# A change to a kernel

A Trainium2 kernel in raw Bass. Each change is traced through the code before it is run; then its result is given, and at the end why.

## The inputs

From the reference program:

~~~python
kernel_name = 'mk_adj_resnorm_d2_adj_r2_2051e1'
_drawn_inputs = setup_inputs
def setup_inputs(seed: int=0):
    np.random.seed(seed)
    _w = jnp.asarray
    def _rec_inputs():
        import jax
        import jax.numpy as jnp
        _gk = jax.random.key(seed)
        x = -0.000929 + 1 * jax.random.normal(jax.random.fold_in(_gk, 1), (8192, 64), jnp.float32)
        _a = jax.random.bernoulli(jax.random.fold_in(_gk, 2), 0.000976562, (8192, 8192))
        _a = jnp.logical_or(_a, jnp.swapaxes(_a, -1, -2))
        _a = jnp.logical_or(_a, jnp.eye(8192, dtype=bool))
        _af = _a.astype(jnp.float32)
        _af = _af * jax.random.uniform(jax.random.fold_in(_gk, 3), (8192, 8192), jnp.float32, 0.05, 0.0423436)
        adj = _af
        return (x, adj)
    x, adj = _rec_inputs()
    def _L0_gnn_setup():
        import jax, jax.numpy as jnp
        import numpy as np
        N, F_IN, F_OUT, K = (8192, 64, 64, 3)
        key = jax.random.key(seed)
        k1, k2, k3, k4 = jax.random.split(key, 4)
        x = jax.random.normal(k1, (N, F_IN), dtype=jnp.float32)
        L_tilde = jax.random.normal(k2, (N, N), dtype=jnp.float32) / np.float32(np.sqrt(N))
        stdv = 1.0 / np.sqrt(F_OUT)
        weights = jax.random.uniform(k3, (K + 1, F_IN, F_OUT), dtype=jnp.float32, minval=-stdv, maxval=stdv)
        bias = jax.random.uniform(k4, (F_OUT,), dtype=jnp.float32, minval=-stdv, maxval=stdv)
        return {'x': x, 'L_tilde': L_tilde, 'weights': weights, 'bias': bias}
    _L0_gnn_all = _L0_gnn_setup()
    _L0_gnn_in = {k: v for k, v in _L0_gnn_all.items() if k in ('weights', 'bias')}
    del _L0_gnn_all
    def _L1_gnn_setup():
        import jax, jax.numpy as jnp
        import numpy as np
        N = 5000
        DIM = 64
        F_CONST = 1.0
        B_CONST = 0.1
        R_CONST = 0.01
        key = jax.random.key(seed)
        k1, k2 = jax.random.split(key)
        t = jnp.zeros((1,), dtype=jnp.float32)
        x = jax.random.uniform(k1, (N, DIM), dtype=jnp.float32)
        A = jax.random.uniform(k2, (N, N), dtype=jnp.float32)
        return {'t': t, 'x': x, 'A': A}
    _L1_gnn_all = _L1_gnn_setup()
    _L1_gnn_in = {k: v for k, v in _L1_gnn_all.items() if k in ('t',)}
    del _L1_gnn_all
    return {'x': x, 'adj': adj, 'L0_gnn_weights': _L0_gnn_in['weights'], 'L0_gnn_bias': _L0_gnn_in['bias'], 'L1_gnn_t': _L1_gnn_in['t']}
def setup_inputs(seed=0):
    import zlib
    import numpy as np
    out = dict(_drawn_inputs(seed))
    spreads = {}
    factors = {}
    for name, (base, spread) in spreads.items():
        noise = np.random.default_rng([zlib.crc32(name.encode()), seed]).standard_normal(out[name].shape)
        drawn = base * np.exp(spread * noise) if base else spread * noise
        out[name] = jnp.asarray(drawn.astype(out[name].dtype))
    for name, factor in factors.items():
        out[name] = (out[name] * factor).astype(out[name].dtype)
    return out
~~~

## The kernel

This version passes the check below. Lines that stand in the diff are not repeated here, as marked.

~~~python
from contextlib import ExitStack
import concourse.bass as bass
from concourse import mybir
P = 128
ALU = mybir.AluOpType
F32 = mybir.dt.float32
F32R = mybir.dt.float32r
# ... lines 8 to 14 stand in the diff
NOW = (0, 1, 0, 1)
DIAGONAL = (DOWN, DOWN3)
class Row:
# ... lines 18 to 50 stand in the diff
    yield from range(first)
    with eng.Fori(first, row.n) as k:
        yield k
def at(k, position):
    return isinstance(k, int) and k == position
def column(row, k, nb):
    if row.sweep == DOWN:
        return (row.r + 1 + k) % nb
    if row.sweep == UP2:
        return (nb - 1) - k
    if row.sweep == DOWN3:
        return k
    return row.r + 1 + k
class Count:
    def __init__(self, eng, name, top, start=0):
        self.eng, self.top = eng, top
        self.reg = eng.alloc_register(name)
        eng.reg_mov(self.reg, start)
    def value(self):
        return self.eng.snap(self.reg, min_val=0, max_val=self.top)
    def add(self, by=1):
        self.eng.reg_add(self.reg, self.reg, by)
def chebyshev_program(nc: bass.Bass, a_blocks, x_rows, x_cols, weights, bias, out):
    nb, _, _, _, wide = a_blocks.shape
    tiles = wide // P
    half = tiles // 2
    feat = x_cols.shape[0]
    off_diagonal = nb * (nb - 1)
    assert feat == 64 and wide == 512 and (off_diagonal // 2) % SLOTS == 0
    many = 4 * nb * nb * tiles
    with ExitStack() as ctx:
        def sb(name, shape, dtype=F32):
            return ctx.enter_context(nc.sbuf_tensor(name, shape, dtype))
        def psum(name, shape):
            return ctx.enter_context(nc.psum_tensor(name, shape, F32))
        def sem(name):
            return ctx.enter_context(nc.semaphore(name))
        a_ring = sb("a_ring", [P, SLOTS, tiles * wide])
        a_diag = sb("a_diag", [P, 2, tiles * wide])
        a_high = sb("a_high", [P, 2, tiles * wide], F32R)
        a_low = sb("a_low", [P, 2, tiles * wide], F32R)
        operand = sb("operand", [P, nb, tiles, 2, 2, feat], F32R)
        staged = sb("staged", [P, tiles, 2, 2 * feat], F32R)
        cols = sb("cols", [P, nb, wide])
        natural = sb("natural", [P, nb, tiles, feat])
# ... lines 96 to 105 stand in the diff
        s_const = sem("s_const")
        s_ident = sem("s_ident")
        s_opinit = sem("s_opinit")
        s_slot = [sem(f"s_slot{i}") for i in range(SLOTS)]
        s_landed = sem("s_landed")
        s_diag = sem("s_diag")
        s_high = sem("s_high")
        s_low = sem("s_low")
        s_high_d = sem("s_high_d")
        s_low_d = sem("s_low_d")
        s_staged_a = sem("s_staged_a")
        s_staged_p = sem("s_staged_p")
        s_tile = sem("s_tile")
        s_zeroed = sem("s_zeroed")
        s_turnin = sem("s_turnin")
        s_turned = sem("s_turned")
        s_result = sem("s_result")
        s_bank = sem("s_bank")
# ... lines 124 to 129 stand in the diff
            quads = Count(sp, "quads", many)
            former = Count(sp, "former", many)
            row_at, col_at, edge = (sp.alloc_register(name) for name in ("row_at", "col_at", "edge"))
            sp.reg_mov(row_at, 0)
            sp.reg_mov(col_at, 1)
            def step(sweep):
                if sweep == DOWN:
                    sp.reg_add(col_at, col_at, 1)
                    sp.reg_alu(col_at, col_at, nb, op=ALU.mod)
                    sp.reg_alu(edge, col_at, row_at, op=ALU.is_equal)
                    sp.reg_add(row_at, row_at, edge)
                    sp.reg_add(col_at, col_at, edge)
                    sp.reg_add(col_at, col_at, edge)
                    sp.reg_alu(col_at, col_at, nb, op=ALU.mod)
                elif sweep == UP2:
                    sp.reg_alu(col_at, col_at, 1, op=ALU.subtract)
                    sp.reg_alu(edge, col_at, row_at, op=ALU.is_equal)
                    sp.reg_alu(row_at, row_at, edge, op=ALU.subtract)
                    sp.reg_alu(row_at, row_at, 0, op=ALU.max)
                    sp.reg_alu(edge, edge, nb, op=ALU.mult)
                    sp.reg_alu(col_at, col_at, edge, op=ALU.max)
                    sp.reg_alu(col_at, col_at, nb - 1, op=ALU.min)
                elif sweep == DOWN3:
                    sp.reg_add(col_at, col_at, 1)
                    sp.reg_alu(edge, col_at, row_at, op=ALU.is_equal)
                    sp.reg_add(row_at, row_at, edge)
                    sp.reg_alu(edge, edge, -nb, op=ALU.mult)
                    sp.reg_add(col_at, col_at, edge)
                    sp.reg_alu(col_at, col_at, 0, op=ALU.max)
                else:
                    sp.reg_add(col_at, col_at, 1)
                    sp.reg_alu(edge, col_at, nb, op=ALU.is_equal)
                    sp.reg_add(row_at, row_at, edge)
                    sp.reg_alu(col_at, col_at, nb, op=ALU.mod)
                    sp.reg_alu(edge, edge, row_at, op=ALU.mult)
                    sp.reg_add(col_at, col_at, edge)
                    sp.reg_alu(edge, edge, 1, op=ALU.min)
                    sp.reg_add(col_at, col_at, edge)
            def quad(sweep, first=False):
                q, f = quads.value(), former.value()
                for s in range(SLOTS):
                    if not first or s == SLOTS - 1:
                        oldest = (s + 1) % SLOTS
                        sp.wait_ge(s_slot[oldest], 16 * (q if oldest else q + 1))
                        sp.sem_inc(s_landed, 1)
                    if not first:
                        sp.wait_ge(s_low, f * (SLOTS * 2) + (s + 1) * 2)
                    r = sp.snap(row_at, min_val=0, max_val=nb - 1)
                    c = sp.snap(col_at, min_val=0, max_val=nb - 1)
                    sp.dma_start(a_ring[:, s, :],
                                 a_blocks[r, c].rearrange("p t i -> p (t i)")).then_inc(s_slot[s], 16)
                    step(sweep)
                quads.add()
                if not first:
                    former.add()
            quad(DOWN, first=True)
            with sp.Fori(1, off_diagonal // SLOTS) as _q:
                quad(DOWN)
            triangle = off_diagonal // 2 // SLOTS
            for sweep, start in ((UP2, (nb - 2, nb - 1)), (DOWN3, (1, 0)), (LAST, (0, 1))):
                sp.reg_mov(row_at, start[0])
                sp.reg_mov(col_at, start[1])
                with sp.Fori(0, triangle) as _q:
                    quad(sweep)
            for s in range(1, SLOTS):
                sp.wait_ge(s_slot[s], 16 * (off_diagonal // SLOTS + 3 * triangle))
                sp.sem_inc(s_landed, 1)
            sp.wait_ge(s_out, 16 * nb)
        @block.scalar
        def _(act):
            def load_diagonal(r, place):
                act.dma_start(a_diag[:, place, :], a_blocks[r, r].rearrange("p t i -> p (t i)")
                              ).then_inc(s_diag, 16)
            for c in range(4):
                part = slice(c * nb // 4, (c + 1) * nb // 4)
                act.dma_start(natural[:, part], x_rows[:, part]).then_inc(s_x[c], 16)
            act.dma_start(cols[feat:P], x_cols.rearrange("f (b i) -> f b i", i=wide)).then_inc(s_const, 16)
# ... lines 207 to 213 stand in the diff
            act.dma_start(turn_w[feat:P, 2, 0:feat], weights[2]).then_inc(s_const, 16)
            total = Count(act, "total", many)
            ring = Count(act, "ring", many)
            slot_no = Count(act, "slot_no", SLOTS - 1)
            diag = Count(act, "diag", many)
            loads = Count(act, "loads", many)
            closed = Count(act, "closed", many)
            norms = Count(act, "norms", many)
            freed = Count(act, "freed", many)
            tile_freed = Count(act, "tile_freed", many)
            col_at = act.alloc_register("col_at")
            handled = [0]
            def round_block(source, ready, done):
                high = a_high[:, total.value() % 2, :]
                for g in range(2):
                    if handled[0] >= 2:
                        act.wait_ge(s_tile, freed.value() + (g + 1) * half)
                    if g == 0:
                        act.wait_ge(*ready())
                    part = slice(g * half * wide, (g + 1) * half * wide)
# ... lines 234 to 247 stand in the diff
                handled[0] += 1
            def diagonal_block(first):
                if first:
                    loads.add()
# ... lines 252 to 274 stand in the diff
                        act.wait_ge(s_opinit, 1)
# ... lines 276 to 327 stand in the diff
            for row in rows(pool, nb):
                for k in blocks(pool, row):
                    if at(k, row.use_at) and row.before:
                        sweep, before = row.before
                        closed.add()
# ... lines 333 to 350 stand in the diff
            ring = Count(pe, "ring", many)
# ... lines 352 to 358 stand in the diff
                y = count.value()
                for t in range(tiles):
                    if t % half == 0:
                        pe.wait_ge(split, y * 2 + (t // half + 1))
                    pe.wait_ge(s_staged_a if t < half else s_staged_p, x * half + (t % half + 1))
# ... lines 364 to 381 stand in the diff
                bank, bank_before = number % 2, (number + 1) % 2
                if row.before:
                    pe.wait_ge(s_bank, banks.value())
                    banks.add()
                for k in blocks(pe, row):
# ... lines 387 to 398 stand in the diff
                row_no.add()
            turn(LAST, 4 * nb)
        @block.vector
        def _(dve):
            nc.vector.memset(operand[:, :, :, :, 1, :].bitcast(F32), 0.0)
            for c in range(4):
                part = slice(c * nb // 4, (c + 1) * nb // 4)
                dve.wait_ge(s_x[c], 16)
                nc.vector.tensor_copy(operand[:, part, :, 0, 0, :], natural[:, part])
                dve.drain()
                last = nc.vector.tensor_tensor(operand[:, part, :, 1, 0, :], natural[:, part],
                                               operand[:, part, :, 0, 0, :], ALU.subtract)
            last.then_inc(s_opinit, 1)
            dve.sem_inc(s_bank, 1)
            total = Count(dve, "total", many)
            ring = Count(dve, "ring", many)
            slot_no = Count(dve, "slot_no", SLOTS - 1)
            diag = Count(dve, "diag", many)
            loads = Count(dve, "loads", many)
            row_no = Count(dve, "row_no", many)
            norms = Count(dve, "norms", many)
            halves = (slice(0, feat), slice(feat, P))
            def split_block(source, count, ready, done):
                x, y = total.value(), count.value()
                for g in range(2):
                    part = slice(g * half * wide, (g + 1) * half * wide)
                    dve.wait_ge(ready, y * 2 + (g + 1))
                    nc.vector.tensor_tensor(a_low[:, x % 2, part], source[:, part],
# ... lines 427 to 451 stand in the diff
                mine, other = halves[now], halves[1 - now]
                if sweep in DIAGONAL:
                    nc.vector.tensor_copy(turn_in[other], cols[other, r])
# ... lines 455 to 460 stand in the diff
                    nc.vector.scalar_tensor_tensor(out=turn_in[mine], in0=acc[mine, bank], scalar=2.0,
                                                   in1=cols[mine, r], op0=ALU.mult, op1=ALU.add
                                                   ).then_inc(s_turnin, 1)
            def store_operand(r, side, value):
                nc.vector.tensor_copy(operand[:, r, :, 0, side, :], value)
# ... lines 466 to 504 stand in the diff
                if sweep in (DOWN, UP2):
                    nc.vector.scalar_tensor_tensor(out=cols[other, r], in0=acc[other, bank], scalar=2.0,
                                                   in1=cols[other, r], op0=ALU.mult, op1=ALU.subtract)
                    nc.vector.tensor_copy(cols[mine, r], turn_in[mine]).then_inc(s_bank, 1)
                elif sweep == DOWN3:
                    nc.vector.tensor_copy(cols[other, r], acc[other, bank]).then_inc(s_bank, 1)
                else:
                    dve.sem_inc(s_bank, 1)
            for row in rows(dve, nb):
                number = row_no.value()
                bank_before = (number + 1) % 2
                blocks_before = total.value()
                multiplied = blocks_before
                for k in blocks(dve, row):
                    if at(k, row.turn_at) and row.before:
                        sweep, before = row.before
                        dve.drain()
                        if sweep in (UP2, LAST) and at(before, nb - 1):
                            dve.wait_ge(s_zeroed, 1)
                        else:
                            dve.wait_ge(s_tile, blocks_before * tiles)
# ... lines 526 to 531 stand in the diff
                            nc.vector.tensor_copy(operand[:, row.r, :, :, 1, :],
                                                  zero[:].rearrange("p (t a f) -> p t a f", a=2, f=feat))
                            dve.drain()
                        store_result(sweep, before, number)
                        if sweep in DIAGONAL:
                            place = (loads.value() + 1) % 2
                            split_block(a_diag[:, place, :], diag, s_high_d, s_low_d)
                            multiplied = total.value()
                    if at(row.n, 0):
                        break
                    split_block(a_ring[:, slot_no.value(), :], ring, s_high, s_low)
                    slot_no.add()
                    dve.reg_alu(slot_no.reg, slot_no.reg, SLOTS, op=ALU.mod)
                if row.diagonal:
                    loads.add()
                    place = (loads.value() + 1) % 2
                    split_block(a_diag[:, place, :], diag, s_high_d, s_low_d)
                if row.before:
                    if row.before[0] in DIAGONAL:
                        dve.wait_ge(s_tile, multiplied * tiles)
                    keep_sums(*row.before, bank_before)
                row_no.add()
# ... lines 554 to 559 stand in the diff
    import concourse.bacc as bacc
    from concourse.bass_utils import run_bass_kernel_spmd
    n, feat = x.shape
    wide = 512
    nb, tiles = n // wide, wide // P
    adj, x = np.asarray(adj), np.asarray(x)
    a_blocks = np.ascontiguousarray(
        adj.reshape(nb, wide, nb, tiles, P).transpose(0, 2, 4, 3, 1))
    x_rows = np.ascontiguousarray(x.reshape(nb, tiles, P, feat).transpose(2, 0, 1, 3))
    arrays = {"a_blocks": a_blocks, "x_rows": x_rows, "x_cols": np.ascontiguousarray(x.T),
              "weights": np.ascontiguousarray(L0_gnn_weights), "bias": np.ascontiguousarray(L0_gnn_bias)}
    nc = bacc.Bacc("TRN2", target_bir_lowering=False, num_devices=1)
    args = [nc.dram_tensor(k, v.shape, F32, kind="ExternalInput").ap() for k, v in arrays.items()]
    out = nc.dram_tensor("out", (nb, P, tiles, feat), F32, kind="ExternalOutput").ap()
    chebyshev_program(nc, *args, out)
    result = run_bass_kernel_spmd(nc, [arrays], core_ids=[0])
    got = result.results[0]["out"]
    return np.ascontiguousarray(got.transpose(0, 2, 1, 3).reshape(n, feat))
~~~

## The check

Each version is built for the chip and then run in the instruction-level simulator with its race detector on. The run must end, and the outputs must be finite and agree with the reference within bounds. A version can fail by a data race, a semaphore race, a deadlock, NaN or inf, wrong values, a read of memory that it has not written, or a refusal by the build. The simulator fills memory that was never written with NaN and refuses most reads of bytes that still belong to an earlier tile.

## Change 1, to the kernel above

~~~diff
--- before.py
+++ after.py
@@ -8,7 +8,8 @@
 ACT = mybir.ActivationFunctionType
 AX_X = mybir.AxisListType.X
 SLOTS = 4
-CUT = 6
+CUT = (0, 6, 8, 9)
+TURN, USE = 2, (4, 4, 6, 7)
 EPS = 1e-5
 F_CONST, B_CONST, R_CONST = 1.0, 0.1, 0.01
 DOWN, UP2, DOWN3, LAST = range(4)
@@ -18,33 +19,34 @@
     def __init__(self, sweep, r, n, before):
         self.sweep, self.r, self.n, self.before = sweep, r, n, before
         self.diagonal = sweep in DIAGONAL
-        latest = max(0, (n if isinstance(n, int) else CUT) - 1)
-        self.turn_at = min(2, latest)
-        self.use_at = min(4, latest)
+        latest = max(0, (n if isinstance(n, int) else CUT[sweep]) - 1)
+        use = USE[before[0]] if before else 0
+        self.turn_at, self.use_at = min(TURN, latest), min(use, latest)
+        self.work_at = tuple(min(k, latest) for k in range(4, use))
 def rows(eng, nb):
     yield Row(DOWN, 0, nb - 1, None)
     with eng.Fori(1, nb) as r:
         yield Row(DOWN, r, nb - 1, (DOWN, r - 1))
     before = (DOWN, nb - 1)
-    for n in range(CUT):
+    for n in range(CUT[UP2]):
         yield Row(UP2, nb - 1 - n, n, before)
         before = (UP2, nb - 1 - n)
-    with eng.Fori(CUT, nb) as n:
+    with eng.Fori(CUT[UP2], nb) as n:
         yield Row(UP2, (nb - 1) - n, n, (UP2, nb - n))
     before = (UP2, 0)
-    for n in range(CUT):
+    for n in range(CUT[DOWN3]):
         yield Row(DOWN3, n, n, before)
         before = (DOWN3, n)
-    with eng.Fori(CUT, nb - 1) as n:
+    with eng.Fori(CUT[DOWN3], nb - 1) as n:
         yield Row(DOWN3, n, n, (DOWN3, n - 1))
     yield Row(DOWN3, nb - 1, nb - 1, (DOWN3, nb - 2))
     yield Row(LAST, 0, nb - 1, (DOWN3, nb - 1))
-    with eng.Fori(1, nb - CUT) as r:
+    with eng.Fori(1, nb - CUT[LAST]) as r:
         yield Row(LAST, r, (nb - 1) - r, (LAST, r - 1))
-    for n in range(CUT - 1, -1, -1):
+    for n in range(CUT[LAST] - 1, -1, -1):
         yield Row(LAST, nb - 1 - n, n, (LAST, nb - 2 - n))
 def blocks(eng, row):
-    first = row.use_at + 1
+    first = max(2, row.use_at + 1)
     if isinstance(row.n, int) and row.n <= first:
         yield from range(max(1, row.n))
         return
@@ -96,10 +98,11 @@
         turn_in = sb("turn_in", [P, wide])
         zero = sb("zero", [P, wide])
         bias_all = sb("bias_all", [P, feat])
-        turn_w = sb("turn_w", [P, 3, P])
+        turn_w = sb("turn_w", [P, 4, P])
         h = sb("h", [P, tiles, feat])
         sq = sb("sq", [P, tiles, feat])
         stat = sb("stat", [P, 2, tiles])
+        eps = sb("eps", [P, 1])
         acc = psum("acc", [P, 2, wide])
         turned = psum("turned", [P, tiles, P])
         s_x = [sem(f"s_x{c}") for c in range(4)]
@@ -124,6 +127,12 @@
         s_var = sem("s_var")
         s_std = sem("s_std")
         s_out = sem("s_out")
+        def staging(sweep, col, t):
+            if sweep == LAST:
+                return (staged[:, t, 0].rearrange("p (a f) -> p a f", a=2),
+                        operand[:, col, t, :, NOW[LAST], :])
+            return (staged[:, t].rearrange("p a f -> p (a f)"),
+                    operand[:, col, t].rearrange("p a s f -> p (a s f)"))
         block = ctx.enter_context(nc.Block())
         @block.sync
         def _(sp):
@@ -207,7 +216,7 @@
             load_diagonal(0, 0)
             act.dma_start(bias_all[:, :], bias.rearrange("(a f) -> a f", a=1).broadcast_to([P, feat])
                           ).then_inc(s_const, 16)
-            act.wait_ge(s_ident, 3)
+            act.wait_ge(s_ident, 5)
             act.dma_start(turn_w[0:feat, 0, 0:feat], weights[1]).then_inc(s_const, 16)
             act.dma_start(turn_w[feat:P, 0, 0:feat], weights[0]).then_inc(s_const, 16)
             act.dma_start(turn_w[0:feat, 2, 0:feat], weights[3]).then_inc(s_const, 16)
@@ -234,14 +243,13 @@
                     act.activation(high[:, part], source[:, part], ACT.Copy).then_inc(done, 1)
                 if handled[0] >= 2:
                     freed.add(tiles)
-            def stage():
+            def stage(sweep):
                 col = act.snap(col_at, min_val=0, max_val=nb - 1)
                 for t in range(half):
                     if handled[0] >= 1:
                         act.wait_ge(s_tile, tile_freed.value() + (t + 1))
-                    act.activation(staged[:, t].rearrange("p a f -> p (a f)"),
-                                   operand[:, col, t].rearrange("p a s f -> p (a s f)"), ACT.Copy
-                                   ).then_inc(s_staged_a, 1)
+                    place, source = staging(sweep, col, t)
+                    act.activation(place, source, ACT.Copy).then_inc(s_staged_a, 1)
                 if handled[0] >= 1:
                     tile_freed.add(tiles)
                 total.add()
@@ -252,23 +260,25 @@
                 place = (loads.value() + 1) % 2
                 round_block(a_diag[:, place, :], lambda: (s_diag, 16 * loads.value()), s_high_d)
                 diag.add()
+            def deviation():
+                norms.add()
+                act.wait_ge(s_var, norms.value())
+                act.activation(stat[:, 1, :], stat[:, 1, :], ACT.Sqrt, scale=1.0 / feat, bias=eps[:, 0:1]
+                               ).then_inc(s_std, 1)
             for row in rows(act, nb):
                 for k in blocks(act, row):
                     if at(k, row.use_at) and row.before:
                         sweep, before = row.before
                         if sweep in (DOWN3, LAST):
-                            norms.add()
-                            act.wait_ge(s_var, norms.value())
-                            act.activation(stat[:, 1, :], stat[:, 1, :], ACT.Sqrt).then_inc(s_std, 1)
+                            deviation()
                         if sweep in DIAGONAL:
                             diagonal_block(first=False)
                             act.reg_mov(col_at, before)
                         closed.add()
-                        act.wait_ge(s_result, closed.value())
+                        if sweep != LAST:
+                            act.wait_ge(s_result, closed.value())
                         if sweep in DIAGONAL:
-                            stage()
-                        if sweep == LAST:
-                            act.dma_start(out[before], natural[:, before]).then_inc(s_out, 16)
+                            stage(sweep)
                     if at(row.n, 0):
                         break
                     if handled[0] == 0:
@@ -276,52 +286,55 @@
                     slot = slot_no.value()
                     round_block(a_ring[:, slot, :], lambda: (s_landed, ring.value() + 1), s_high)
                     act.reg_mov(col_at, column(row, k, nb))
-                    stage()
+                    stage(row.sweep)
                     ring.add()
                     slot_no.add()
                     act.reg_alu(slot_no.reg, slot_no.reg, SLOTS, op=ALU.mod)
+                if row.before and row.before[0] == LAST:
+                    act.wait_ge(s_result, closed.value())
+                    act.dma_start(out[row.before[1]], natural[:, row.before[1]]).then_inc(s_out, 16)
                 if row.diagonal:
                     split_before = diag.value()
                     diagonal_block(first=True)
                     act.reg_mov(col_at, row.r)
-                    stage()
+                    stage(row.sweep)
                     if not (row.sweep == DOWN3 and at(row.r, nb - 1)):
                         act.reg_mov(col_at, (row.r + 1) % nb)
                         if row.before:
                             act.wait_ge(s_low_d, split_before * 2)
                         load_diagonal(act.snap(col_at, min_val=0, max_val=nb - 1), loads.value() % 2)
-            norms.add()
-            act.wait_ge(s_var, norms.value())
-            act.activation(stat[:, 1, :], stat[:, 1, :], ACT.Sqrt).then_inc(s_std, 1)
+            deviation()
             closed.add()
             act.wait_ge(s_result, closed.value())
             act.dma_start(out[nb - 1], natural[:, nb - 1]).then_inc(s_out, 16)
         @block.gpsimd
         def _(pool):
             nc.gpsimd.memset(zero[:], 0.0)
+            nc.gpsimd.memset(eps[:], EPS)
             nc.gpsimd.memset(turn_w[:], 0.0).then_inc(s_ident, 1)
             pool.wait_ge(s_ident, 1)
-            nc.gpsimd.affine_select(out=turn_w[:, 0, feat:P], in_=turn_w[:, 0, feat:P],
-                                    compare_op=ALU.not_equal, fill=1.0, base=0,
-                                    pattern=[[-1, feat]], channel_multiplier=1).then_inc(s_ident, 1)
-            nc.gpsimd.affine_select(out=turn_w[:, 1, feat:P], in_=turn_w[:, 1, feat:P],
-                                    compare_op=ALU.not_equal, fill=1.0, base=-feat,
-                                    pattern=[[-1, feat]], channel_multiplier=1).then_inc(s_ident, 1)
+            for kind, sides in ((DOWN, (0,)), (UP2, (1,)), (LAST, (0, 1))):
+                for side in sides:
+                    rows_of_side = slice(side * feat, (side + 1) * feat)
+                    nc.gpsimd.affine_select(out=turn_w[rows_of_side, kind, feat:P],
+                                            in_=turn_w[rows_of_side, kind, feat:P],
+                                            compare_op=ALU.not_equal, fill=1.0, base=0,
+                                            pattern=[[-1, feat]], channel_multiplier=1).then_inc(s_ident, 1)
             closed = Count(pool, "closed", many)
             tile_freed = Count(pool, "tile_freed", many)
             col_at = pool.alloc_register("col_at")
             handled = [0]
+            pool.wait_ge(s_ident, 5)
             pool.wait_ge(s_opinit, 1)
             def wait_for_result():
                 pool.wait_ge(s_result, closed.value())
-            def stage():
+            def stage(sweep):
                 col = pool.snap(col_at, min_val=0, max_val=nb - 1)
                 for t in range(half, tiles):
                     if handled[0] >= 1:
                         pool.wait_ge(s_tile, tile_freed.value() + (t + 1))
-                    nc.gpsimd.tensor_copy(staged[:, t].rearrange("p a f -> p (a f)"),
-                                          operand[:, col, t].rearrange("p a s f -> p (a s f)")
-                                          ).then_inc(s_staged_p, 1)
+                    place, source = staging(sweep, col, t)
+                    nc.gpsimd.tensor_copy(place, source).then_inc(s_staged_p, 1)
                 if handled[0] >= 1:
                     tile_freed.add(tiles)
                 handled[0] += 1
@@ -333,18 +346,18 @@
                         if sweep in DIAGONAL:
                             pool.reg_mov(col_at, before)
                             wait_for_result()
-                            stage()
+                            stage(sweep)
                     if at(row.n, 0):
                         break
                     pool.reg_mov(col_at, column(row, k, nb))
                     if at(k, row.use_at) and row.before and row.before[0] not in DIAGONAL:
                         wait_for_result()
-                    stage()
+                    stage(row.sweep)
                 if row.diagonal:
                     pool.reg_mov(col_at, row.r)
                     if at(row.n, 0) and row.before:
                         wait_for_result()
-                    stage()
+                    stage(row.sweep)
         @block.tensor
         def _(pe):
             total = Count(pe, "total", many)
@@ -352,7 +365,7 @@
             diag = Count(pe, "diag", many)
             row_no = Count(pe, "row_no", many)
             banks = Count(pe, "banks", many, start=1)
-            def multiply(bank, start, on_diagonal=False):
+            def multiply(sweep, bank, start, on_diagonal=False):
                 x = total.value()
                 high, low = a_high[:, x % 2, :], a_low[:, x % 2, :]
                 count, split = (diag, s_low_d) if on_diagonal else (ring, s_low)
@@ -364,18 +377,19 @@
                     part = slice(t * wide, (t + 1) * wide)
                     nc.tensor.matmul(acc[:, bank, :], staged[:, t, 0, :], high[:, part],
                                      start=start and t == 0, stop=False, skip_group_check=True)
-                    nc.tensor.matmul(acc[:, bank, :], staged[:, t, 0, :], low[:, part],
-                                     start=False, stop=False, skip_group_check=True)
-                    nc.tensor.matmul(acc[:, bank, :], staged[:, t, 1, :], high[:, part],
-                                     start=False, stop=False, skip_group_check=True).then_inc(s_tile, 1)
+                    last = nc.tensor.matmul(acc[:, bank, :], staged[:, t, 0, :], low[:, part],
+                                            start=False, stop=False, skip_group_check=True)
+                    if sweep != LAST:
+                        last = nc.tensor.matmul(acc[:, bank, :], staged[:, t, 1, :], high[:, part],
+                                                start=False, stop=False, skip_group_check=True)
+                    last.then_inc(s_tile, 1)
                 total.add()
                 count.add()
             def turn(sweep, number):
                 pe.wait_ge(s_turnin, number)
-                kind = {DOWN: 0, UP2: 1, DOWN3: 2, LAST: 1}[sweep]
                 for t in range(tiles):
                     last = nc.tensor.matmul(turned[:, t, :], turn_in[:, t * P:(t + 1) * P],
-                                            turn_w[:, kind, :], start=True, stop=True)
+                                            turn_w[:, sweep, :], start=True, stop=True)
                 last.then_inc(s_turned, 1)
             for row in rows(pe, nb):
                 number = row_no.value()
@@ -387,12 +401,12 @@
                     if at(k, row.turn_at) and row.before:
                         turn(row.before[0], number)
                     if at(k, row.use_at) and row.before and row.before[0] in DIAGONAL:
-                        multiply(bank_before, False, on_diagonal=True)
+                        multiply(row.before[0], bank_before, False, on_diagonal=True)
                     if at(row.n, 0):
                         break
-                    multiply(bank, at(k, 0))
+                    multiply(row.sweep, bank, at(k, 0))
                 if row.diagonal:
-                    multiply(bank, at(row.n, 0), on_diagonal=True)
+                    multiply(row.sweep, bank, at(row.n, 0), on_diagonal=True)
                 elif at(row.n, 0):
                     nc.tensor.matmul(acc[:, bank, :], zero[:, 0:P], zero[:, :], start=True, stop=False,
                                      skip_group_check=True).then_inc(s_zeroed, 1)
@@ -427,25 +441,25 @@
                                             a_high[:, x % 2, part], ALU.subtract).then_inc(done, 1)
                 total.add()
                 count.add()
-            def layer_norm(dst, src):
-                mean, var = stat[:, 0, :], stat[:, 1, :]
-                nc.vector.tensor_reduce(out=mean, in_=src, op=ALU.add, axis=AX_X)
+            def center():
+                mean = stat[:, 0, :]
+                nc.vector.tensor_reduce(out=mean, in_=h[:], op=ALU.add, axis=AX_X)
                 dve.drain()
-                nc.vector.tensor_scalar(mean, mean, 1.0 / feat, None, ALU.mult)
+                nc.vector.scalar_tensor_tensor(out=h[:], in0=mean.unsqueeze(2).broadcast_to([P, tiles, feat]),
+                                               scalar=-1.0 / feat, in1=h[:], op0=ALU.mult, op1=ALU.add)
                 dve.drain()
-                nc.vector.tensor_tensor(src, src, mean.unsqueeze(2).broadcast_to([P, tiles, feat]),
-                                        ALU.subtract)
+            def square():
+                nc.vector.tensor_tensor(sq[:], h[:], h[:], ALU.mult)
                 dve.drain()
-                nc.vector.tensor_tensor(sq[:], src, src, ALU.mult)
+                nc.vector.tensor_reduce(out=stat[:, 1, :], in_=sq[:], op=ALU.add, axis=AX_X
+                                        ).then_inc(s_var, 1)
+                norms.add()
+            def normalise(r):
+                dve.wait_ge(s_std, norms.value())
+                nc.vector.reciprocal(stat[:, 0, :], stat[:, 1, :])
                 dve.drain()
-                nc.vector.tensor_reduce(out=var, in_=sq[:], op=ALU.add, axis=AX_X)
-                dve.drain()
-                nc.vector.tensor_scalar(var, var, 1.0 / feat, EPS, ALU.mult, ALU.add).then_inc(s_var, 1)
-                norms.add()
-                dve.wait_ge(s_std, norms.value())
-                nc.vector.reciprocal(var, var)
-                dve.drain()
-                return nc.vector.tensor_tensor(dst, src, var.unsqueeze(2).broadcast_to([P, tiles, feat]),
+                return nc.vector.tensor_tensor(natural[:, r], h[:],
+                                               stat[:, 0, :].unsqueeze(2).broadcast_to([P, tiles, feat]),
                                                ALU.mult)
             def gather_result(sweep, r, bank):
                 now = NOW[sweep]
@@ -455,6 +469,7 @@
                 if sweep == DOWN:
                     nc.vector.tensor_copy(turn_in[mine], acc[mine, bank]).then_inc(s_turnin, 1)
                 elif sweep == LAST:
+                    nc.vector.tensor_copy(turn_in[other], acc[other, bank])
                     nc.vector.tensor_tensor(turn_in[mine], acc[mine, bank], cols[mine, r], ALU.add
                                             ).then_inc(s_turnin, 1)
                 else:
@@ -466,39 +481,52 @@
                 dve.drain()
                 return nc.vector.tensor_tensor(operand[:, r, :, 1, side, :], value,
                                                operand[:, r, :, 0, side, :], ALU.subtract)
+            def work_on(step, sweep, r, number):
+                by_rows, share = turned[:, :, feat:P], turned[:, :, 0:feat]
+                if step == 0:
+                    dve.wait_ge(s_turned, number)
+                if sweep == DOWN3:
+                    if step == 0:
+                        nc.vector.tensor_tensor(h[:], natural[:, r], share, ALU.add)
+                        dve.drain()
+                        center()
+                    elif step == 1:
+                        square()
+                elif sweep == LAST:
+                    outer = stat[:, 0, :]
+                    if step == 0:
+                        nc.vector.tensor_tensor(sq[:], natural[:, r], by_rows, ALU.mult)
+                        nc.vector.tensor_scalar(h[:], natural[:, r], -B_CONST, F_CONST, ALU.mult, ALU.add)
+                        dve.drain()
+                        nc.vector.tensor_reduce(out=outer, in_=sq[:], op=ALU.add, axis=AX_X)
+                        dve.drain()
+                    elif step == 1:
+                        nc.vector.scalar_tensor_tensor(
+                            out=h[:], in0=outer.unsqueeze(2).broadcast_to([P, tiles, feat]),
+                            scalar=-R_CONST, in1=h[:], op0=ALU.mult, op1=ALU.add)
+                        dve.drain()
+                        nc.vector.tensor_tensor(h[:], h[:], natural[:, r], ALU.add)
+                        dve.drain()
+                    else:
+                        center()
+                        square()
             def store_result(sweep, r, number):
-                dve.wait_ge(s_turned, number)
                 side = 1 - NOW[sweep]
                 by_rows, share = turned[:, :, feat:P], turned[:, :, 0:feat]
-                if sweep == DOWN:
-                    nc.vector.tensor_tensor(natural[:, r], natural[:, r], share, ALU.add)
+                if sweep in (DOWN, UP2):
+                    dve.wait_ge(s_turned, number)
                     store_operand(r, side, by_rows).then_inc(s_result, 1)
-                elif sweep == UP2:
-                    store_operand(r, side, by_rows).then_inc(s_result, 1)
+                    if sweep == DOWN:
+                        nc.vector.tensor_tensor(natural[:, r], natural[:, r], share, ALU.add)
+                        dve.drain()
+                        nc.vector.tensor_tensor(natural[:, r], natural[:, r],
+                                                bias_all[:].unsqueeze(1).broadcast_to([P, tiles, feat]), ALU.add)
                 elif sweep == DOWN3:
-                    nc.vector.tensor_tensor(h[:], natural[:, r], share, ALU.add)
-                    dve.drain()
-                    nc.vector.tensor_tensor(h[:], h[:], bias_all[:].unsqueeze(1).broadcast_to([P, tiles, feat]),
-                                            ALU.add)
-                    dve.drain()
-                    layer_norm(natural[:, r], h[:])
+                    normalise(r)
                     dve.drain()
                     store_operand(r, side, natural[:, r]).then_inc(s_result, 1)
                 else:
-                    outer = stat[:, 0, :]
-                    nc.vector.tensor_tensor(sq[:], natural[:, r], by_rows, ALU.mult)
-                    nc.vector.tensor_scalar(h[:], natural[:, r], -B_CONST, F_CONST, ALU.mult, ALU.add)
-                    dve.drain()
-                    nc.vector.tensor_reduce(out=outer, in_=sq[:], op=ALU.add, axis=AX_X)
-                    dve.drain()
-                    nc.vector.tensor_scalar(outer, outer, R_CONST, None, ALU.mult)
-                    dve.drain()
-                    nc.vector.tensor_tensor(h[:], h[:], outer.unsqueeze(2).broadcast_to([P, tiles, feat]),
-                                            ALU.subtract)
-                    dve.drain()
-                    nc.vector.tensor_tensor(h[:], h[:], natural[:, r], ALU.add)
-                    dve.drain()
-                    layer_norm(natural[:, r], h[:]).then_inc(s_result, 1)
+                    normalise(r).then_inc(s_result, 1)
             def keep_sums(sweep, r, bank):
                 now = NOW[sweep]
                 mine, other = halves[now], halves[1 - now]
@@ -526,6 +554,9 @@
                         if sweep == DOWN:
                             dve.wait_ge(s_const, 6 * 16)
                         gather_result(sweep, before, bank_before)
+                    for step, position in enumerate(row.work_at):
+                        if at(k, position):
+                            work_on(step, *row.before, number)
                     if at(k, row.use_at) and row.before:
                         sweep, before = row.before
                         if row.sweep == DOWN3:
@@ -554,6 +585,8 @@
             dve.drain()
             dve.wait_ge(s_zeroed, 2)
             gather_result(LAST, nb - 1, (4 * nb + 1) % 2)
+            for step in range(3):
+                work_on(step, LAST, nb - 1, 4 * nb)
             store_result(LAST, nb - 1, 4 * nb)
 def kernel(x, adj, L0_gnn_weights, L0_gnn_bias, L1_gnn_t):
     import numpy as np
~~~

### Trace

1. The hunks in order.
- `CUT` becomes a tuple, with `TURN` and `USE` added. `Row` gets `work_at`, `rows` uses `CUT[sweep]`, and `blocks` uses `max(2, use_at + 1)`.
- `turn_w` grows to 4 kinds, `eps` is new, and `staging()` is new.
- ACT waits `s_ident` 5. `stage(sweep)` and `deviation()` are new. The LAST output DMA moves to the row end.
- Pool: `eps` memset, four affine selects, a wait for 5, and `stage(sweep)`.
- PE: `multiply(sweep, ...)` drops the `staged[:, t, 1]` matmul in LAST, and `turn` indexes `turn_w` by sweep.
- DVE: `layer_norm` is split into `center`, `square` and `normalise`. LAST gather copies `turn_in[other]`. `work_on` is new. DOWN stores the operand first and adds the bias to `natural`. The tail runs three work steps.

2. Row ranges, nb = 16. DOWN3 unrolls n = 0..7, then `Fori(8, 15)`, then n = 15. LAST has r = 0, then `Fori(1, 7)` for r = 1..6 with n = 14..9, then n = 8..0 for r = 7..15. UP2 is unchanged. Each row appears once, so SP's block order still matches.

3. Can a symbolic row have too few blocks for its unrolled positions? UP2: use 4, first 5, n >= 6. DOWN3: `latest` 7, use 6, first 7, n >= 8. LAST: `latest` 8, use 7, first 8, n >= 9. All fit. For integer n = 8 in LAST, use is 7 and `range(8)` covers it. For n = 1 or 0 all positions are 0; turn, work steps and store then run in code order at k = 0.

4. Row DOWN 0 has no `before`, so `use_at` is 0. Without the `max(2, ...)` only one block would be unrolled, and ACT's `handled[0] >= 2` would be traced wrongly in the loop. With first = 2, handled is 0, 1, then 2 on entering `Fori(2, 15)`. The maximum is what keeps this right.

5. Does the later use position let a column be staged before its result? In DOWN3 `column` is k and the row before is k = n-1. With n = 8 that is k = 7 against use 6; with n = 7 it is k = 6 = `use_at`, where ACT and Pool wait on `s_result` first. In LAST row 0, column 15 is k = 14, after use 6. UP2 keeps 4. The order holds.

6. LAST staging. `staged[:, t, 0]` viewed as [P, 2, 64] takes `operand[:, col, t, :, 1, :]`, also [P, 2, 64]: the high part feeds acc rows 0:64, the low part rows 64:128. The two matmuls multiply both by `high` and `low`. The sum of the halves is the full product. The diagonal of DOWN3 row 15 falls inside LAST row 0: ACT and Pool call `stage(sweep)` with `row.before`'s sweep, and PE calls `multiply(row.before[0], ...)`. All three agree on DOWN3.

7. Does the turn add the halves correctly? Gather copies `acc[other]` to rows 0:64 and writes `acc[mine] + cols[mine]` to rows 64:128. DOWN3's `keep_sums` stored `cols[other]`, rows 64:128, which is LAST's `mine`. `turn_w` kind 3 has an identity on both sides in columns 64:128, so `by_rows` is the sum. Kinds 0 and 1 keep one identity, and kind 2 needs none, since DOWN3 reads only `share`. For n = 0 the zero matmul covers both acc halves.

8. Affine selects: for side 1 the slice starts at partition 64 with base 0. That is an identity if the channel index counts from the operand's first partition. The Trainium skill does not say. The old full-height call used base -64, consistent with that counting. A residual risk remains. Increments are 1 memset + 4 selects = 5, matching both waits of 5.

9. `eps` has no increment of its own. The later `turn_w` memset increments `s_ident`, and completion needs all cores' writes to have landed; each Q7 core takes its share in order (Trainium skill, GPSIMD Engine Reference). Pool waits for that memset before the selects, and ACT waits for 5 before any Sqrt. The write is ordered.

10. Statistics. `center` writes `stat[:, 0]`, drains, updates `h`, and drains. `square` writes `sq`, drains, reduces to `stat[:, 1]` and increments `s_var`. ACT computes sqrt(sum/64 + eps) and increments `s_std`; `normalise` waits, takes the reciprocal into `stat[:, 0]`, drains and multiplies. LAST steps 0 and 1 drain between `sq`/`h`, the reduce, and both `h` updates. Between steps only `split_block` runs, which leaves `h`, `sq` and `stat` alone. No read-after-write lacks a drain.

11. Can the new order deadlock? In LAST, `s_var` comes at DVE position 6 before split 6, needing only `s_high` for block 5. ACT reaches `deviation()` at 7 after block 6. DVE finishes split 6 and waits `s_std` at 7, which needs nothing from block 7. Pool's `wait_for_result` at 7 is met by that store. For n = 1 in DOWN3, PE turns at k = 0 before multiplying, DVE works, ACT roots, DVE stores: no cycle.

12. Removed waits: ACT skips `s_result` at use in LAST, but the row end has `act.wait_ge(s_result, closed.value())` before the DMA of `natural[:, before]`. Rows 0..14 plus the tail give 16 DMAs, meeting `16 * nb`.

13. DOWN increments `s_result` before DVE reads `turned` for `share`. Could PE overwrite it? The next turn needs `s_turnin`, which DVE issues after `dve.drain()`. Waiters on that `s_result` read `operand`, not `natural`. The bias needs `s_const`: cols, bias and four weights are 6 x 16, waited for at the DOWN gather. Bias added once in DOWN replaces the add in DOWN3.

14. `turn_in` reuse: DOWN3 and LAST wait `s_turned` in step 0, the others in `store_result`, before the next gather. New DVE operations take at most one PSUM tensor (`share`, `by_rows` or `acc`).

15. Space, bytes per partition: ring 32768, diag/high/low 49152, operand 65536, staged 4096, cols 32768, natural 16384, turn_in and zero 4096, bias 256, turn_w 2048, h and sq 2048, stat 32, eps 4. Total 209188 against about 208 KiB. It fits even if small tensors are padded.

16. Final DVE part: `s_zeroed` 2, gather, three work steps, store. PE issues `turn(LAST, 64)`, and ACT runs `deviation()` then the last DMA. `s_var` and `s_std` both end at 32.

17. No fault was followed to a failure. The riskiest new access is PE's read of `turn_w[:, 3]` through the sliced affine selects; its order is closed by `act.wait_ge(s_ident, 5)` before the weight DMAs that `s_const` counts. The version is expected to pass, with the partition base of the select as the main doubt.

Verdict before the run: it passes the check (chance of passing: 85 in 100).

### Result

The version passed the check.

## Why change 1 passed

A near version failed with a data race:

~~~text
RaceCondition: Single-core race (core 0)
WRITE(a_high) without proper synchronization with prior op READ(a_high) which is PE instruction #9, but this WRITE is only synchronized with PE instructions through #6.
Prior Instruction I-18313 :  PE Matmult out=[dt.float32@acc_set:R[PE_tmp_18278][[1024, 128], [1, 512]]] in=[dt.float32r@a_high_set:R[PE_tmp_18307][[4096, 128], [1, 512]], dt.float32r@staged_set+640:[[1024, 128], [1, 128]]] start_tensor_calc=False stop_tensor_calc=False tile_size=(128, 128) tile_position=(0, 0)  update:S[s_tile]++1
[cut]
~~~

From that version to this one:

~~~diff
--- before.py
+++ after.py
@@ -47,5 +47,5 @@
         yield Row(LAST, nb - 1 - n, n, (LAST, nb - 2 - n))
 def blocks(eng, row):
-    first = row.use_at + 1
+    first = max(2, row.use_at + 1)
     if isinstance(row.n, int) and row.n <= first:
         yield from range(max(1, row.n))
~~~

The rule comes from the code. `round_block` emits its wait on `s_tile` and its `freed.add(tiles)` only if `handled[0] >= 2`. `handled` is a Python list read while the code is traced, so a `Fori` body keeps whatever was true when it was traced.

Row DOWN 0 has no `before`, so this change makes `use_at` 0. In the passing version, `max(2, row.use_at + 1)` unrolls two blocks. The loop over 2..14 is then traced at 2 and contains the wait. The kernel before the change had `use_at` 4 there, so five blocks were unrolled.

The near version unrolled one block and traced the loop at 1. Its rounds of ring blocks in that row had no guard of their own; the diagonal round after the loop had one, but with `freed` still at 0. Only `stage`, guarded by `handled[0] >= 1`, tied ACT to PE. Before rounding block 2 into `a_high` half 0, ACT had waited for tiles 0 and 1 of block 0, which is 2 x 3 = 6 matmuls, the message's "through #6". Matmul #9 is the last of tile 2, and `staged_set+640` is 2 x 256 + 128, i.e. `staged[:, 2, 1]`. The second half of that round covers tile 2, so the write is likely that one; the message names only `WRITE(a_high)`. `freed` also stayed behind for later rows.

The trace in hindsight. The forecast was right. Step 4 decided it: it saw that one unrolled block would trace `handled[0] >= 2` wrongly and that `max(2, ...)` prevents this. It did not follow the omission to the overwritten tiles. Step 8 stayed open on how a select starting at partition 64 counts its channels. The pass supports the count from the operand's first partition in the simulator, since a misplaced identity would spoil the sums; it says nothing about the chip. Step 15's total of 209188 recounts correctly. Step 17 names the `turn_w` read as riskiest, though the near version broke at the place of step 4.

To carry over. When a change alters how many iterations are unrolled before a hardware loop, check every Python-time condition, such as `handled[0] >= 2`, at the value it has when the loop body is traced. Include the first row, which has no predecessor.
